# A change to a kernel

A Trainium2 kernel in raw Bass. Each change is traced through the code before it is run; then its result is given, and at the end why.

## The kernel

This version passes the check below. Parts that the changes do not touch are left out, as marked.

~~~python
from contextlib import ExitStack
import concourse.bass as bass
from concourse import mybir
P = 128
F32 = mybir.dt.float32
BF16 = mybir.dt.bfloat16
F16 = mybir.dt.float16
I32 = mybir.dt.int32
ALU = mybir.AluOpType
ACT = mybir.ActivationFunctionType
X = mybir.AxisListType.X
BIG = 1.0e30
# ... lines 13 to 16 left out
def graph_layers(nc, x, xT, src, dst, etype, w0, w1, W, WT, attn_src, attn_dst, out):
    N, D = x.shape
    E = src.shape[0]
    R = W.shape[0]
    H, HD = attn_src.shape
    DC = D // P
    NT = -(-N // P) + 1
# ... lines 24 to 27 left out
    B = P // H
    NB = -(-(ET + NT - 2) // B)
    STEPS = B * NB
    BLK = -(-STEPS // P)
# ... lines 32 to 34 left out
    RH = R * H
    AW = D + H
    KW = 2 * P + 2
    SLOTS = B + 1
    assert D == H * HD and B * H == P
    BK = NT // 2
# ... lines 41 to 60 stand in the diff
    step_tile_d = dram("step_tile_d", [KP], I32)
    y_d = dram("y_d", [NP_, D], F32)
    ha_d = dram("ha_d", [NP_ - P, R * AW], F32)
    x1_d = dram("x1_d", [NP_, D], F32)
    kl_d = dram("kl_d", [KP * H, KW], F32)
    near_d = dram("near_d", [KP * P], BF16)
# ... lines 67 to 72 stand in the diff
            return ctx.enter_context(nc.sbuf_tensor(name, shape, dt))
        def sem(name):
            return ctx.enter_context(nc.semaphore(name))
        nodes = sb("nodes", [P, NT * AW], F32)
        RW = 25600
        region = sb("region", [P, RW], F32)
# ... lines 79 to 83 left out
        ident = sb("ident", [P, P], F32)
        iota_row = sb("iota_row", [P, P], F32)
        iota_n = sb("iota_n", [P, SPAN], F32)
        pick = sb("pick", [P, H * SLOTS], F32)
        ones = sb("ones", [P, 1], F32)
        part = sb("part", [P, 1], F32)
# ... lines 90 to 92 left out
        bucket_row = sb("bucket_row", [1, KR], I32)
        wab = sb("wab", [P, DC, 2 * RH], F32)
        job_row = sb("job_row", [1, 32], I32)
        ps = ctx.enter_context(nc.psum_tensor("ps", [P, 8, 512], F32))
        def view(base, at, *shape):
            n = 1
            for s in shape:
                n *= s
            v = base[:, at:at + n]
            names = "abcd"[:len(shape)]
            if len(shape) > 1:
# ... lines 104 to 110 stand in the diff
        bt = view(region, 3 * KR, KR)
# ... lines 112 to 134 stand in the diff
                n *= d
            assert n % 2 == 0
# ... lines 137 to 157 stand in the diff
        o = 0
        y_idx = view(edge_z, o, COLS).bitcast(I32); o += COLS
# ... lines 160 to 163 left out
        misc = view(nodes, NT * D, NT * H)
        w_i = view(edge_z, o, KR).bitcast(I32); o += KR
        p_i = view(edge_z, o, KR).bitcast(I32); o += KR
        v_col = view(edge_z, o, KR).bitcast(I32); o += KR
# ... lines 168 to 197 left out
        b_f = misc[:, 88:96]
        acol = misc[:, 96:96 + 2 * DC].rearrange("p (a c) -> p a c", a=2)
        hsel = misc[:, 104:108]
        tmp4 = misc[:, 112:116]
# ... lines 202 to 213 stand in the diff
        h_out = view(region, o, R, AW); o += R * AW
# ... lines 215 to 271 left out
        moments_at = [view(region, o + 4 * h, 2, 2) for h in range(4)]; o += 16
# ... lines 273 to 280 stand in the diff
            hm_made lev_ps lev_in swept picked_made fore_made drop_made carry_kept peaked shifted factors fm_made fm_ps
# ... lines 282 to 289 stand in the diff
         b_made, prod_made, bsel_made, z_made, zl_made, turned, sloped, run_made, hm_made, lev_ps, lev_in, swept,
         picked_made, fore_made, drop_made, carry_kept, peaked, shifted, factors, fm_made, fm_ps, scaled, exps,
         w_turned, w_ready, aparts, sel_made, acc_zero, msgs, segs, added, den_made, rden_made, res_made, sum_made,
         x2_ps, fin_made) = [sem(n) for n in names]
        xt_in = [sem(f"xt_in{h}") for h in range(2)]
        y_stored = [sem(f"y_stored{h}") for h in range(2)]
        x1_kept = [sem(f"x1_kept{h}") for h in range(2)]
        near_in = [sem(f"near_in{h}") for h in range(2)]
        kl_in = [sem(f"kl_in{h}") for h in range(2)]
# ... lines 299 to 304 stand in the diff
        ds = bass.ds
# ... lines 306 to 313 stand in the diff
                    body(2 * i + n, n % 2, i + n // 2)
            if (end - first) % 2:
# ... lines 316 to 318 left out
        def in_batches(body):
            for i in range(-2, NB + 2):
# ... lines 321 to 326 stand in the diff
            else:
                eng.wait_ge(win_v, k - k // 4)
# ... lines 329 to 343 left out
        def _(v):
            n = [0]
            def do(ins):
# ... lines 347 to 357 stand in the diff
            do(v.tensor_copy(iota8[:, :], it_i[:, 0:R]))
            do(v.tensor_scalar(four_i, it_i[:, 0:P], PP // 2, PP // 2, ALU.logical_shift_right, ALU.logical_shift_left))
# ... lines 360 to 365 stand in the diff
            do(v.tensor_scalar(batch_first, batch_first, part[:, 0:1], None, ALU.is_gt))
            for b in range(BLK):
                last = v.tensor_scalar(kf[:, b:b + 1], part[:, 0:1], float(P * b), None, ALU.add)
            do(last)
            v.wait_ge(edges_in, 16 * 6)
# ... lines 371 to 379 stand in the diff
            v.scalar_tensor_tensor(out=v_row, in0=v_row, scalar=1.0, in1=inside, op0=ALU.add,
                                   op1=ALU.mult).then_inc(v_made, 1)
            v.wait_ge(v_made, 1)
# ... lines 383 to 388 left out
            for c in range(DC):
                for a in range(2):
                    last = v.tensor_scalar(blk[:, c, a * H + 4 * c:a * H + 4 * c + 4], hsel[:, 0:4],
                                           acol[:, a, c:c + 1], None, ALU.mult)
# ... lines 393 to 398 stand in the diff
            do(v.tensor_scalar(cols_i, cols_i, 7, None, ALU.logical_shift_right))
            do(v.tensor_copy(cols_f, cols_i))
# ... lines 401 to 407 left out
            do(v.tensor_tensor(col_end, col_at, cols_f, ALU.add))
            do(v.tensor_scalar(col_128, col_at, float(P), None, ALU.mult))
# ... lines 410 to 416 stand in the diff
            do(v.tensor_tensor(wd[:, 0, :], wins_to, new_f, ALU.subtract))
# ... lines 418 to 462 stand in the diff
            v.tensor_copy(w_h, w_i).then_inc(wp_made, 1)
            v.wait_ge(grids_made, 2)
            v.wait_ge(split_made, 4)
            v.wait_ge(wp_made, 4)
# ... lines 467 to 472 left out
            def values_of(k):
                v.wait_ge(at_made, k + 1)
                if k >= 3:
                    v.wait_ge(moved, k - 2)
                v.tensor_tensor(at[k % 3][:, 0, :, :, :], same[k % 2], rows_of(v_high, k, HC), ALU.mult).then_inc(at_filled, 1)
                v.tensor_tensor(at[k % 3][:, 1, :, :, :], same[k % 2], rows_of(v_low, k, HC), ALU.mult).then_inc(at_filled, 1)
            def windows_of(k):
# ... lines 480 to 494 stand in the diff
                if k + 1 < NBT:
                    places_of(k + 1)
# ... lines 497 to 503 stand in the diff
                    do(v.tensor_tensor(col_upto, col_end.unsqueeze(1).to_broadcast([P, BLK, BK]),
                                       kf[:, 0:BLK].unsqueeze(2).to_broadcast([P, BLK, BK]), ALU.is_gt))
# ... lines 506 to 509 left out
                if k == 3:
                    do(v.tensor_tensor(before[0:1, :, :], rank[0:1, :].unsqueeze(1).to_broadcast([1, BK, BK]),
                                       iota_row[0:1, 0:BK].unsqueeze(2).to_broadcast([1, BK, BK]), ALU.is_equal))
                    do(v.tensor_tensor(before[0:1, :, :], before[0:1, :, :],
# ... lines 514 to 523 stand in the diff
            v.tensor_scalar(y_local, cells_i, -1.0, None, ALU.add).then_inc(y_ready, 1)
            def pad_rows():
                for a, pad in enumerate((int(NO_NODE), 0, 0)):
                    v.memset(rows_i[:, a, FULL, :], pad).then_inc(pads_set, 1)
            def edge_rows():
                v.wait_ge(edges_in, 16 * 15)
                for a in range(3):
                    last = v.tensor_copy(rows_f[:, :, a * P:(a + 1) * P], rows_i[:, a, :, :])
# ... lines 532 to 900 left out
        def _(sp):
# ... lines 902 to 912 left out
            for a, arr in ((src_i, src), (dst_i, dst)):
                sp.dma_start(a[0:even, :], arr[0:even * KR].rearrange("(p e) -> p e", e=KR)).then_inc(edges_in, 16)
                sp.dma_start(a[even:FULLR, :],
                             arr[even * KR:FULLR * KR].rearrange("(p e) -> p e", e=KR)).then_inc(edges_in, 16)
# ... lines 917 to 922 stand in the diff
            for it in range(ITN):
                if it == 3:
                    sp.dma_start(w_nat, W.rearrange("r (c p) f -> p r c f", p=P)).then_inc(w_in, 16)
                if it + 2 < ITN:
                    load_chunk(it + 2)
# ... lines 928 to 933 stand in the diff
# ... lines 934 to 1062 left out
            sp.dma_start(out[(NT - 2) * P:N, :], fin[2 * ((ITN - 1) % 4)][0:N - (NT - 2) * P, :]).then_inc(stored[(ITN - 1) % 4], 16)
            for n in range(4):
                sp.wait_ge(stored[n], 32 * ((ITN + 2 - n) // 4) + (16 if n == (ITN - 1) % 4 else 0))
        @block.gpsimd
# ... lines 1067 to 1073 stand in the diff
                    g.wait_ge(segs0, 4 * (c - RING) + 4)
                for u in range(4):
                    k = 4 * c + u
                    g.indirect_dma_start(rows0[c % RING][:, u, :], None, y_d,
                                         bass.IndirectOffsetOnAxis(ap=y_idx[:, k:k + 1], axis=0),
                                         bounds_check=node_bound, oob_is_err=True).then_inc(gath0[c % RING], 16)
            def gather_step_rows():
                g.wait_ge(setup, SU["tiles"])
                g.wait_ge(rows_stored, 16)
                for b in range(BLK):
# ... lines 1084 to 1089 stand in the diff
            def inverse_deviation(t):
# ... lines 1091 to 1133 left out
        def _(a):
            def by_blocks(row):
                return row.rearrange("p (t b) -> p b t", b=BLK)
            def keep_products(tile):
                par, h = tile // 2 % 2, tile % 2
                a.wait_ge(y_ps, tile + 1)
                if tile >= 4 and h == 0:
# ... lines 1141 to 1170 stand in the diff
                    for c in range(DC):
                        a.copy(wab[:, c, 0:RH].rearrange("p (r h) -> p r h", r=R), wps[:, c, :, 0, :])
                        last = a.copy(wab[:, c, RH:2 * RH].rearrange("p (h r) -> p r h", r=R), wps[:, c, :, 1, :])
                    last.then_inc(sort_in, 1)
            a.copy(grid_p, iota_row[:, 0:HC].unsqueeze(2).to_broadcast([P, HC, 2])).then_inc(grids_made, 1)
# ... lines 1176 to 1215 stand in the diff
                    a.wait_ge(segs0, 4 * (c - SEL) + 4)
                for u in range(4):
                    last = a.activation(sel0[c % SEL][:, u, :], iota_n[:, :], ACT.Abs,
                                        bias=y_local[:, 4 * c + u:4 * c + u + 1], scale=-1.0)
# ... lines 1220 to 1334 left out
        def _(t):
# ... lines 1336 to 1340 left out
            def products(tile):
                it, h = tile // 2, tile % 2
                if h == 0:
                    t.wait_ge(xt_in[it % 2], 16 * (it // 2 + 1))
                if tile >= 2:
                    t.wait_ge(y_done, tile - 1)
                for c in range(DC):
                    mm = t.matmul(ps[:, tile % 2, :], lhsT=x_t[it % 2][:, c, h * P:(h + 1) * P], rhs=w01[:, c, :],
                                  start=(c == 0), stop=(c == DC - 1))
# ... lines 1350 to 1379 stand in the diff
                                mm = t.matmul(ps[:, 6, fc * 2 * RH + r * 2 * H:fc * 2 * RH + (r + 1) * 2 * H],
# ... lines 1381 to 1423 stand in the diff
                for u in range(4):
                    if c:
                        t.wait_ge(added0, 4 * (c - 1) + u + 1)
                    for h in range(2):
                        mm = t.matmul(ps[:, u, h * D:(h + 1) * D], lhsT=sel0[c % SEL][:, u, h * P:(h + 1) * P],
# ... lines 1429 to 1593 left out
~~~

## The check

Each version is built for the chip and then run in the instruction-level simulator with its race detector on. The run must end, and the outputs must be finite and agree with the reference within bounds. A version can fail by a data race, a semaphore race, a deadlock, NaN or inf, wrong values, a read of memory that it has not written, or a refusal by the build. The simulator fills memory that was never written with NaN and refuses most reads of bytes that still belong to an earlier tile. The race detector takes semaphore waits and drains, with what follows from them, as order. Queue order serves between TensorE's matmuls and transposes, except in the row-tile case below; on another engine it does not order a compute instruction's write after an earlier compute instruction's read, whatever the distance. It also counts as data races, when nothing orders them, two engines on one PSUM bank and 32-partition quadrant, reads included; two matmuls from different row tiles of one tiling mode into one bank and quadrant; and two Pool instructions in which different Q7 cores both read or both write the same 16 partitions, the cores being counted from each operand's start partition. A wait on an engine's compute instruction covers its earlier compute instructions. Most reads of SBUF or PSUM bytes last written under another tensor's name are refused, padding included.

## Change 1, to the kernel above

~~~diff
--- before.py
+++ after.py
@@ -41,20 +41,28 @@
     SPAN = 2 * P
     KR = BLK * P
     FULLR = E // KR
-    PP = 4
-    TB = PP * BLK
-    NBT = -(-(-(-E // KR)) // PP)
-    HC = P // 2
-    WW = (TB * P + BK * (2 * HC - 2)) // HC
+    PP = 2
+    TBG = PP * BLK
+    TB = 2 * TBG
+    NBT = -(-(-(-E // KR)) // (2 * PP))
+    NG2 = 2 * NBT
+    HC = P // 4
+    WW = (TBG * P + BK * (2 * HC - 2)) // HC
+    NPAIR = -(-BK // 2)
+    HIGH = 4096
+    NTAB = 3
     COLS = -(-((E + BK * (P - 1)) // P) // 8) * 8
     NG = COLS // 4
     RING = 5
     SEL = 3
-    OH = COLS // 2
-    MASKED = 18
-    EARLY = BK - MASKED
-    WIDE_AT, WAB_AT = 20, 28
+    OH = 4 * P
+    MASKED = 9
+    EARLY = 6
+    GOES_AT, WAB_AT, Q_AT = 20, 28, 35
+    WROWS = KR * P // HC
     assert WW <= P and COLS <= KR and OH <= 512 and E <= P * KR and NP_ * 512 < 2 ** 24
+    assert WW * HC < HIGH and HIGH * HIGH <= 2 ** 24 and KR < HIGH and COLS * P // HC + WW <= WROWS and NPAIR <= 16
+    assert OH < COLS <= 2 * OH and OH % 4 == 0 and NT - 1 - Q_AT <= NBT // 2 and 2 * NBT * PP <= P
     def dram(name, shape, dt):
         return nc.dram_tensor(name, shape, dt, kind="Internal").ap()
     edge_rows_d = dram("edge_rows_d", [KP, 4 * P], F32)
@@ -67,6 +75,7 @@
     last_d = dram("last_d", [1 + KP], F32)
     first_d = dram("first_d", [KP + 1], F32)
     whole_d = dram("whole_d", [2, KP], F32)
+    place_d = [dram(f"place{n}_d", [WROWS, HC], F32) for n in range(NTAB)]
     level_d = dram("level_d", [KP // B, 2 * H * SLOTS], F32)
     with ExitStack() as ctx:
         def sb(name, shape, dt):
@@ -104,7 +113,6 @@
                 v = v.rearrange(f"p ({' '.join(names)}) -> p {' '.join(names)}",
                                 **{k: s for k, s in zip(names, shape)})
             return v
-        GA = 13312
         src_i = view(region, 0, KR).bitcast(I32)
         dst_i = view(region, KR, KR).bitcast(I32)
         loc_i = view(region, 2 * KR, KR).bitcast(I32)
@@ -112,23 +120,34 @@
         v_row = view(region, 4 * KR, KR)
         q_row = view(region, 5 * KR, KR)
         inside = view(region, 6 * KR, KR)
+        zeros = view(region, 7 * KR, KR)
+        it_i = view(region, 8 * KR, KR).bitcast(I32)
         far = [view(region, (9 + n) * KR, KR) for n in range(2)]
         o = 11 * KR
+        pair, c_row = [view(region, o + KR * n, KR) for n in range(2)]; o += 2 * KR
+        pair_i, bit_i = pair.bitcast(I32), c_row.bitcast(I32)
         earlier, batch_first, batch_past = [view(region, o + P * n, P) for n in range(3)]; o += 3 * P
-        wide = view(region, o, 8 * PP, 2 * BK); o += 16 * PP * BK
-        jumps = view(region, o, 8 * PP, BK)
-        before = view(region, o, BK, BK)
-        col_upto = view(region, o + BK * BK, BLK, BK); o += 8 * PP * BK
-        assert BK * BK + BLK * BK <= 8 * PP * BK
-        cnt, cols_f, key, col_at, col_128, new_f, wins_to, base, start, rank, col_end = \
-            [view(region, o + BK * n, BK) for n in range(11)]; o += 11 * BK
+        before = view(region, o, BK, BK); o += BK * BK
+        col_of, col_upto = [view(region, o + BLK * BK * n, BLK, BK) for n in range(2)]; o += 2 * BLK * BK
+        cols_f, key, col_at, col_128, new_f, wins_to, base, rank, col_end = \
+            [view(region, o + BK * n, BK) for n in range(9)]; o += 9 * BK
         cols_i = view(region, o, BK).bitcast(I32); o += BK
         ends_i = view(region, o, 2, BK).bitcast(I32); o += 2 * BK
         ends_f = view(region, o, 2, BK); o += 2 * BK
         wd = view(region, o, 2, BK); o += 2 * BK
-        col_of = view(region, o, BLK, BK); o += BLK * BK
-        assert o <= GA and P // PP == 8 * PP
-        it_i = view(region, 8 * KR, KR).bitcast(I32)
+        cnt, start = [view(region, o + 2 * NPAIR * n, NPAIR, 2) for n in range(2)]; o += 4 * NPAIR
+        cnt_i = view(region, o, 2, NPAIR).bitcast(I32); o += 2 * NPAIR
+        cnt_all, start_all = [view(region, o + NPAIR * n, NPAIR) for n in range(2)]; o += 2 * NPAIR
+        midway = view(region, o, NPAIR); o += NPAIR
+        goes_row = view(region, o, WW); o += WW
+        goes_i = view(region, o, P).bitcast(I32); o += P
+        stage = [view(region, o + 2 * HC * n, 2, HC) for n in range(4)]; o += 8 * HC
+        o += o % 2
+        GA = o
+        shift_i = it_i
+        place_i = src_i
+        jumps = view(region, 0, WW, BK)
+        assert WW * BK <= 3 * KR
         def view16(base, at, *shape):
             n = 1
             for d in shape:
@@ -137,21 +156,19 @@
             flat = base[:, at:at + n // 2].bitcast(F16)
             names = "abcd"[:len(shape)]
             return flat.rearrange(f"p ({' '.join(names)}) -> p {' '.join(names)}", **{k: d for k, d in zip(names, shape)})
-        S_c = [view16(region, COLS // 2 * n, COLS) for n in range(2)]
-        halves = [view16(region, 2 * KR + 2 * HC * n, 2, 2, HC) for n in range(2)]
+        table = [view(region, 2 * n * KR, KR) for n in range(NTAB)]
         part_i = view(region, 2 * KR, KR).bitcast(I32)
         v_high, v_low = [view16(region, KR + KR // 2 * n, KR) for n in range(2)]
         same = [view16(region, 3 * KR + HC * TB // 2 * n, TB // 2, HC, 2) for n in range(2)]
         w_h, p_h = [view16(region, 5 * KR + KR // 2 * n, KR) for n in range(2)]
         grid_p = view16(region, 6 * KR, HC, 2)
-        grid_w = view16(region, 7 * KR, WW, 2)
-        assert HC * TB <= 2 * KR and TB % 2 == 0 and HC <= KR and WW <= KR and COLS <= KR and 4 * HC <= KR
+        grid_w = view16(region, 6 * KR + HC, WW, 2)
+        assert HC * TB <= KR and TB % 4 == 0 and HC + WW <= KR and NTAB <= 3
         q_i = view(region, 9 * KR, KR).bitcast(I32)
         w_f = view(region, 10 * KR, KR)
-        masks = [view(region, GA + KR // 2 * t, KR // 2).bitcast(BF16) for t in range(BK)]
-        iota_c = view(region, RW - COLS, COLS)
-        cells_i = iota_c.bitcast(I32)
-        assert BK * KR // 2 <= RW - GA - COLS and 2 * COLS <= 2 * KR
+        masks = [view(region, GA + KR // 2 * t, KR // 2).bitcast(BF16) for t in range(NPAIR)]
+        cells_i = view(region, RW - COLS, COLS).bitcast(I32)
+        assert GA + NPAIR * KR // 2 <= RW - COLS
         win = [view16(region, GA, TB, WW)] + [view16(region, GA + TB * WW // 2 * n, TB // 2, WW, 2) for n in range(1, 4)]
         at = [view16(region, GA + 2 * TB * WW + TB * HC * n, 2, TB // 2, HC, 2) for n in range(3)]
         assert GA + 2 * TB * WW + 3 * TB * HC <= RW - COLS
@@ -202,12 +219,7 @@
         four_i = misc[:, 128:256].bitcast(I32)
         pt_i = misc[:, 256:257].bitcast(I32)
         blk = misc[:, 264:264 + DC * 2 * H].rearrange("p (c n) -> p c n", c=DC)
-        goes_f = misc[:, 192:192 + 8 * PP]
-        goes_i = misc[:, 224:224 + 8 * PP].bitcast(I32)
-        col_i = misc[:, 296:296 + 8 * PP].bitcast(I32)
-        odd_i = misc[:, 328:328 + 8 * PP].bitcast(I32)
-        goes_col = misc[:, 360:360 + 8 * PP]
-        sides = misc[:, 128:128 + 16 * PP].rearrange("p (s k) -> p s k", s=2)
+        center, minus_one = misc[:, 360:361], misc[:, 361:362]
         o = prep_end
         wT_sb = view(region, o, DC, R * D); o += DC * R * D
         x_two = [view(region, o + 2 * D * h, 2, D) for h in range(2)]; o += 4 * D
@@ -273,8 +285,8 @@
         veps_at = [view(region, o + 2 * h, 2) for h in range(4)]; o += 8
         rstd_at = [view(region, o + 2 * h, 2) for h in range(4)]; o += 8
         names = """pads_set edges_in acol_in w_in iotas setup sort_ps sort_in y_ps y_done y_kept bt_made masked counted v_made
-            wd_made cells_made scans summed wp_made split_made grids_made at_made at_filled win_v win_a moved halves_made s_near s_made
-            o_ps y_ready segs0 sel0_near sel0_made added0 pool_turns rows_stored firsts_made step_rows steps_stored
+            goes_made cells_made scans summed wp_made split_made grids_made at_made at_filled win_v win_a moved staged s_near
+            cells_ps y_ready segs0 sel0_near sel0_made added0 pool_turns rows_stored firsts_made step_rows steps_stored
             tables_ps tables_out local_out lasts_io near_kept firsts_io kl_kept links_io links_made wT_in relu_made
             stats_made stats_seen aggr_made veps_made rstd_made xn_made xt_ps xts_made unit_made unit_copied h_stored jobs_made
             begun mask_made st_near st_made b_made prod_made bsel_made z_made zl_made turned sloped run_made
@@ -282,8 +294,8 @@
             scaled exps w_turned w_ready aparts sel_made acc_zero msgs segs added den_made rden_made res_made sum_made
             x2_ps fin_made""".split()
         (pads_set, edges_in, acol_in, w_in, iotas, setup, sort_ps, sort_in, y_ps, y_done, y_kept, bt_made, masked,
-         counted, v_made, wd_made, cells_made, scans, summed, wp_made, split_made, grids_made, at_made, at_filled, win_v, win_a, moved,
-         halves_made, s_near, s_made, o_ps, y_ready, segs0, sel0_near, sel0_made, added0, pool_turns, rows_stored,
+         counted, v_made, goes_made, cells_made, scans, summed, wp_made, split_made, grids_made, at_made, at_filled, win_v, win_a, moved,
+         staged, s_near, cells_ps, y_ready, segs0, sel0_near, sel0_made, added0, pool_turns, rows_stored,
          firsts_made, step_rows, steps_stored, tables_ps, tables_out, local_out, lasts_io, near_kept, firsts_io,
          kl_kept, links_io, links_made, wT_in, relu_made, stats_made, stats_seen, aggr_made, veps_made, rstd_made,
          xn_made, xt_ps, xts_made, unit_made, unit_copied, h_stored, jobs_made, begun, mask_made, st_near, st_made,
@@ -299,6 +311,8 @@
         links_in = [sem(f"links_in{h}") for h in range(2)]
         x1_in = [sem(f"x1_in{h}") for h in range(8)]
         stored = [sem(f"stored{h}") for h in range(4)]
+        placed = [sem(f"placed{n}") for n in range(NTAB)]
+        table_in = [sem(f"table_in{h}") for h in range(2)]
         gath0 = [sem(f"gath_first{s}") for s in range(RING)]
         gath = [[sem(f"gath{s}{q}") for q in range(4)] for s in range(4)]
         block = ctx.enter_context(nc.Block())
@@ -306,8 +320,9 @@
         ITN = NT // 2
         assert NT % 2 == 0
         SU = {}
-        PS = {"counts": 1, "v": 2, "wide": 2, "wab": 7, "q": 8, "bucket": 9}
-        IN = {"v": 2, "wide": 6, "wab": 7, "q": 9, "w_f": 10, "bucket": 12, "cells": 12}
+        PS = {"counts": 1, "v": 2, "goes": 3, "wab": 4, "q": 5, "bucket": 6}
+        IN = {"v": 2, "goes": 3, "wab": 4, "q": 6, "w_f": 7, "bucket": 9, "cells": 9}
+        CELLS = [(0, OH), (OH, COLS)]
         def in_pairs(eng, first, end, body):
             with eng.Fori(0, (end - first) // 2) as i:
                 for n in range(first, first + 2):
@@ -321,6 +336,8 @@
                 body(i)
         def on_scalar(k):
             return k % 4 == 0
+        def y_tile_at(k):
+            return Q_AT + k // 2 + 1 if k % 2 and Q_AT + k // 2 + 1 < NT else None
         def window_ready(eng, k):
             if on_scalar(k):
                 eng.wait_ge(win_a, k // 4 + 1)
@@ -347,11 +364,10 @@
                 n[0] += 1
                 ins.then_inc(setup, 1)
                 v.wait_ge(setup, n[0])
-            v.memset(src_i, NT * P).then_inc(pads_set, 1)
+            v.memset(src_i, (2 * NPAIR + 2) * SPAN).then_inc(pads_set, 1)
             v.memset(dst_i, 0).then_inc(pads_set, 1)
             v.memset(minus_half[:, :], -0.5).then_inc(pads_set, 1)
             v.wait_ge(iotas, 2)
-            do(v.tensor_copy(iota_c, it_i[:, 0:COLS]))
             do(v.tensor_copy(iota_row[:, :], it_i[:, 0:P]))
             do(v.tensor_copy(iota_n[:, :], it_i[:, 0:SPAN]))
             do(v.tensor_copy(part[:, :], pt_i))
@@ -360,6 +376,11 @@
             SU["iotas"] = n[0]
             do(v.tensor_scalar(ident[:, :], iota_row[:, :], part[:, 0:1], None, ALU.is_equal))
             do(v.memset(ones[:, :], 1.0))
+            do(v.memset(center, HIGH * 1.5 - 0.5))
+            do(v.memset(minus_one, -1.0))
+            do(v.memset(start, 0.0))
+            do(v.tensor_scalar(midway, iota_row[:, 0:NPAIR], 2.0, 0.75, ALU.mult, ALU.add))
+            SU["midway"] = n[0]
             do(v.tensor_scalar(earlier, iota_row[:, :], part[:, 0:1], None, ALU.is_gt))
             do(v.tensor_copy(batch_first, four_i))
             do(v.tensor_scalar(batch_past, batch_first, float(PP), part[:, 0:1], ALU.add, ALU.is_gt))
@@ -371,9 +392,20 @@
             do(v.tensor_scalar(loc_i, src_i, 8, None, ALU.logical_shift_right))
             v.tensor_copy(bt, loc_i).then_inc(bt_made, 1)
             v.wait_ge(bt_made, 1)
+            do(v.tensor_scalar(bit_i, loc_i, 1, None, ALU.bitwise_and))
+            do(v.tensor_scalar(pair_i, src_i, 9, None, ALU.logical_shift_right))
+            do(v.tensor_scalar(shift_i, bit_i, 12.0, None, ALU.mult))
+            do(v.tensor_scalar(c_row, bit_i, float(HIGH - 1), 1.0, ALU.mult, ALU.add))
+            do(v.tensor_copy(pair, pair_i))
             for t in range(MASKED):
-                v.tensor_scalar(masks[t], bt, float(t), 0.0, ALU.is_equal, ALU.add,
-                                accum_out=cnt[:, t:t + 1]).then_inc(masked, 1)
+                v.scalar_tensor_tensor(out=masks[t], in0=pair, scalar=float(t), in1=c_row, op0=ALU.is_equal, op1=ALU.mult,
+                                       accum_out=cnt_all[:, t:t + 1]).then_inc(masked, 1)
+            v.wait_ge(masked, MASKED)
+            v.wait_ge(counted, NPAIR - MASKED)
+            do(v.tensor_copy(cnt_i[:, 0, :], cnt_all))
+            do(v.tensor_scalar(cnt_i[:, 1, :], cnt_i[:, 0, :], 12, None, ALU.logical_shift_right))
+            do(v.tensor_scalar(cnt_i[:, 0, :], cnt_i[:, 0, :], HIGH - 1, None, ALU.bitwise_and))
+            v.tensor_copy(cnt, cnt_i.rearrange("p b t -> p t b")).then_inc(counted, 1)
             do(v.tensor_scalar(loc_i, src_i, SPAN - 1, None, ALU.bitwise_and))
             do(v.scalar_tensor_tensor(out=v_row, in0=dst_i, scalar=512.0, in1=loc_i, op0=ALU.mult, op1=ALU.add))
             do(v.tensor_scalar(inside, bt, float(BK), None, ALU.is_lt))
@@ -393,6 +425,7 @@
             do(last)
             SU["blk"] = n[0]
             v.wait_ge(sort_ps, PS["counts"])
+            starts = start.rearrange("p t b -> p (t b)")[:, 0:BK]
             before_p, first_p, past_p, total_p = [ps[:, 7, BK * k:BK * (k + 1)] for k in range(4)]
             each = ones[:, 0:1].to_broadcast([P, BK])
             do(v.tensor_scalar(cols_i, total_p, float(P - 1), None, ALU.add))
@@ -410,7 +443,7 @@
             do(v.tensor_tensor(ends_i[:, 0, :], first_p, col_128, ALU.add))
             do(v.scalar_tensor_tensor(out=ends_i[:, 1, :], in0=past_p, scalar=float(HC - 1), in1=col_128,
                                       op0=ALU.add, op1=ALU.add))
-            do(v.tensor_scalar(ends_i, ends_i, 6, None, ALU.logical_shift_right))
+            do(v.tensor_scalar(ends_i, ends_i, 5, None, ALU.logical_shift_right))
             do(v.tensor_copy(ends_f, ends_i))
             do(v.tensor_tensor(new_f, ends_f[:, 1, :], ends_f[:, 0, :], ALU.subtract))
             do(v.tensor_tensor_scan(wins_to, each, new_f, 0.0, ALU.mult, ALU.add))
@@ -418,45 +451,47 @@
             do(v.tensor_tensor(base, ends_f[:, 0, :], wd[:, 0, :], ALU.subtract))
             do(v.tensor_copy(wd[:, 1, :], base))
             do(v.tensor_tensor(wd[:, 1, 1:BK], base[:, 1:BK], base[:, 0:BK - 1], ALU.subtract))
-            do(v.scalar_tensor_tensor(out=start, in0=base, scalar=float(-HC), in1=before_p, op0=ALU.mult, op1=ALU.add))
-            do(v.scalar_tensor_tensor(out=start, in0=start, scalar=-1.0, in1=col_128, op0=ALU.add, op1=ALU.add))
-            SU["wd"] = n[0]
-            v.wait_ge(masked, MASKED)
-            v.wait_ge(counted, BK - MASKED)
+            do(v.scalar_tensor_tensor(out=starts, in0=base, scalar=float(-HC), in1=before_p, op0=ALU.mult, op1=ALU.add))
+            do(v.tensor_tensor(starts, starts, col_128, ALU.add))
+            do(v.scalar_tensor_tensor(out=start_all, in0=start[:, :, 1], scalar=float(HIGH), in1=start[:, :, 0],
+                                      op0=ALU.mult, op1=ALU.add))
             v.memset(q_row, 0.0).then_inc(summed, 1)
             def put(t):
                 v.wait_ge(scans, t + 1)
                 v.wait_ge(summed, t + 1)
                 v.copy_predicated(q_row, masks[t].bitcast(mybir.dt.int16), ranks[t % 2]).then_inc(summed, 1)
             ranks = [ps[:, 2 + 2 * n:4 + 2 * n, :].rearrange("p b n -> p (b n)")[:, 0:KR] for n in range(2)]
-            for t in range(BK):
+            for t in range(NPAIR):
                 if t == 1:
                     v.wait_ge(sort_in, IN["v"])
                 if t >= 2:
                     v.wait_ge(summed, t)
-                v.tensor_tensor_scan(ranks[t % 2], ones[:, 0:1].to_broadcast([P, KR]), masks[t], start[:, t:t + 1],
+                v.tensor_tensor_scan(ranks[t % 2], ones[:, 0:1].to_broadcast([P, KR]), masks[t], start_all[:, t:t + 1],
                                      ALU.mult, ALU.add).then_inc(scans, 1)
                 if t >= 1:
                     put(t - 1)
-            put(BK - 1)
-            v.wait_ge(sort_in, IN["wide"])
-            do(v.scalar_tensor_tensor(out=jumps, in0=wide[:, :, 0:BK], scalar=part[:, 0:1], in1=wide[:, :, BK:2 * BK],
-                                      op0=ALU.is_le, op1=ALU.mult))
-            do(v.tensor_reduce(goes_f, jumps, X, ALU.add))
-            do(v.tensor_scalar(goes_i, goes_f, part[:, 0:1], None, ALU.add))
-            do(v.tensor_scalar(col_i, goes_i, 1, None, ALU.logical_shift_right))
-            do(v.tensor_scalar(odd_i, goes_i, 1, None, ALU.bitwise_and))
-            do(v.tensor_copy(goes_col, col_i))
-            SU["goes"] = n[0]
-            do(v.tensor_copy(sides[:, 1, :], odd_i))
-            do(v.tensor_scalar(sides[:, 0, :], sides[:, 1, :], -1.0, 1.0, ALU.mult, ALU.add))
-            v.tensor_scalar(part_i, v_col, 11, 4, ALU.logical_shift_right, ALU.logical_shift_left).then_inc(split_made, 1)
-            v.tensor_scalar(v_col, v_col, 2047, None, ALU.bitwise_and).then_inc(split_made, 1)
-            v.wait_ge(split_made, 2)
-            v.tensor_copy(v_high, part_i).then_inc(split_made, 1)
-            v.tensor_scalar(v_low, v_col, 2.0 ** -7, None, ALU.mult).then_inc(split_made, 1)
+                if t == 1:
+                    v.tensor_tensor(jumps, iota_row[:, 0:WW].unsqueeze(2).to_broadcast([P, WW, BK]),
+                                    wd[:, 0, :].unsqueeze(1).to_broadcast([P, WW, BK]), ALU.is_ge).then_inc(goes_made, 1)
+                if t == NPAIR // 2:
+                    v.wait_ge(goes_made, 2)
+                    do(v.tensor_reduce(goes_row, jumps, X, ALU.add))
+                    v.tensor_tensor(goes_row, goes_row, iota_row[:, 0:WW], ALU.add).then_inc(goes_made, 1)
+                if t == NPAIR // 2 + 1:
+                    v.tensor_scalar(part_i, v_col, 11, 4, ALU.logical_shift_right, ALU.logical_shift_left).then_inc(split_made, 1)
+                    v.tensor_scalar(v_col, v_col, 2047, None, ALU.bitwise_and).then_inc(split_made, 1)
+                if t == NPAIR // 2 + 2:
+                    v.wait_ge(split_made, 2)
+                    v.tensor_copy(v_high, part_i).then_inc(split_made, 1)
+                    v.tensor_scalar(v_low, v_col, 2.0 ** -7, None, ALU.mult).then_inc(split_made, 1)
+            put(NPAIR - 1)
+            v.wait_ge(summed, NPAIR + 1)
+            do(v.tensor_copy(place_i, q_row))
+            do(v.tensor_tensor(place_i, place_i, shift_i, ALU.logical_shift_right))
+            do(v.tensor_scalar(place_i, place_i, HIGH - 1, None, ALU.bitwise_and))
+            v.tensor_copy(q_row, place_i).then_inc(summed, 1)
             v.wait_ge(sort_in, IN["q"])
-            v.tensor_scalar(w_i, q_i, 6, None, ALU.logical_shift_right).then_inc(wp_made, 1)
+            v.tensor_scalar(w_i, q_i, 5, None, ALU.logical_shift_right).then_inc(wp_made, 1)
             v.tensor_scalar(p_i, q_i, HC - 1, None, ALU.bitwise_and).then_inc(wp_made, 1)
             v.wait_ge(wp_made, 2)
             v.tensor_copy(p_h, p_i).then_inc(wp_made, 1)
@@ -480,15 +515,14 @@
                 if k >= 4:
                     v.wait_ge(moved, k - 3)
                 v.tensor_tensor(win[k % 4], grid(grid_w, WW), rows_of(w_h, k, WW), ALU.is_equal).then_inc(win_v, 1)
-            def halves_of(k):
+            def stage_of(k):
                 v.wait_ge(moved, k + 1)
-                if k >= 2:
-                    v.wait_ge(o_ps, k - 1)
-                v.tensor_tensor(halves[k % 2][0:WW, :, :, :],
-                                ps[0:WW, 2 + k % 2, 0:2 * HC].rearrange("p (v n) -> p v n", v=2).unsqueeze(2)
-                                .to_broadcast([WW, 2, 2, HC]),
-                                sides[0:WW, :, k].unsqueeze(1).unsqueeze(3).to_broadcast([WW, 2, 2, HC]),
-                                ALU.mult).then_inc(halves_made, 1)
+                if k >= 4:
+                    for n in range(2 * k - 8, 2 * k - 6):
+                        v.wait_ge(placed[n % NTAB], 16 * (n // NTAB + 1))
+                v.tensor_reduce(stage[k % 4][0:WW, :, :],
+                                ps[0:WW, 2 + k % 2, 0:4 * HC].rearrange("p (s v n) -> p s n v", s=2, v=2),
+                                X, ALU.add).then_inc(staged, 1)
             places_of(0)
             for k in range(NBT):
                 values_of(k)
@@ -497,7 +531,7 @@
                 if k + 1 < NBT and not on_scalar(k + 1):
                     windows_of(k + 1)
                 if k:
-                    halves_of(k - 1)
+                    stage_of(k - 1)
                 if k == 1:
                     do(v.tensor_tensor(col_of, col_at.unsqueeze(1).to_broadcast([P, BLK, BK]),
                                        kf[:, 0:BLK].unsqueeze(2).to_broadcast([P, BLK, BK]), ALU.is_le))
@@ -514,10 +548,18 @@
                                        iota_row[0:1, 0:BK].unsqueeze(1).to_broadcast([1, BK, BK]), ALU.mult))
                     do(v.tensor_reduce(key[0:1, :], before[0:1, :, :], X, ALU.add))
                     v.tensor_copy(job_row[0:1, 0:BK], key[0:1, :]).then_inc(jobs_made, 1)
-            halves_of(NBT - 1)
-            for h in range(2):
+            stage_of(NBT - 1)
+            for h, (first, end) in enumerate(CELLS):
+                end = min(-(-end // P) * P, KR)
+                v.wait_ge(table_in[h], 16 * NTAB)
+                for m in range(1, NTAB):
+                    last = v.tensor_tensor(table[0][:, first:end], table[0][:, first:end], table[m][:, first:end], ALU.add)
+                    if m < NTAB - 1:
+                        do(last)
+                last.then_inc(cells_made, 1)
+            for h, (first, end) in enumerate(CELLS):
                 v.wait_ge(sort_in, IN["cells"] + h + 1)
-                v.tensor_scalar(y_idx[:, h * OH:(h + 1) * OH], cells_i[:, h * OH:(h + 1) * OH], 9, None,
+                v.tensor_scalar(y_idx[:, first:end], cells_i[:, first:end], 9, None,
                                 ALU.logical_shift_right).then_inc(y_ready, 1)
             v.wait_ge(y_ready, 2)
             do(v.tensor_scalar(cells_i, cells_i, 511, None, ALU.bitwise_and))
@@ -917,6 +959,10 @@
                 sp.dma_start(a[FULLR:FULLR + 1, 0:E - FULLR * KR],
                              arr[FULLR * KR:E].rearrange("(p e) -> p e", p=1)).then_inc(edges_in, 16)
             load_chunk(1)
+            sp.wait_ge(iotas, 3)
+            sp.wait_ge(w_in, 32)
+            for n in range(NTAB):
+                sp.dma_start(place_d[n].rearrange("(p w) e -> p (w e)", p=P), zeros).then_inc(w_in, 16)
             for a, att in enumerate((attn_src, attn_dst)):
                 sp.dma_start(acol[:, a, :], att.rearrange("h d -> (h d)").rearrange("(c p) -> p c", p=P),
                              allow_slow_non_contiguous=True).then_inc(acol_in, 16)
@@ -928,6 +974,14 @@
                 sp.wait_ge(y_kept, 2 * it + 2)
                 sp.dma_start(y_d[2 * it * P:2 * it * P + 2 * P, :].rearrange("(t p) n -> p t n", p=P),
                              y_two[it % 2]).then_inc(y_stored[it % 2], 16)
+            for n in range(NTAB):
+                sp.wait_ge(placed[n], 16 * ((NG2 - n + NTAB - 1) // NTAB))
+            for h, (first, end) in enumerate(CELLS):
+                end = min(-(-end // P) * P, KR)
+                for n in range(NTAB):
+                    sp.dma_start(table[n][:, first:end].rearrange("c (b s) -> c b s", s=P),
+                                 place_d[n].rearrange("(b c w) e -> c b (w e)", c=P, w=P // HC)
+                                 [:, first // P:end // P, :]).then_inc(table_in[h], 16)
             sp.wait_ge(pads_set, 6)
             for a, arr in enumerate((dst, src, etype)):
                 sp.dma_start(rows_i[:, a, 0:FULL, :],
@@ -1067,7 +1121,9 @@
         def _(g):
             g.iota(it_i, [[1, KR]], base=0, channel_multiplier=0).then_inc(iotas, 1)
             g.iota(pt_i, [[0, 1]], base=0, channel_multiplier=1).then_inc(iotas, 1)
+            g.memset(zeros, 0.0).then_inc(iotas, 1)
             node_bound = g.snap(g.to_reg(NP_ - 1))
+            place_bound = g.snap(g.to_reg(WROWS - 1))
             row_bound = g.snap(g.to_reg((NP_ - P) * R - 1))
             def gather_columns(c):
                 if c >= RING:
@@ -1084,6 +1140,21 @@
                     g.indirect_dma_start(step_f[:, b, :], None, edge_rows_d,
                                          bass.IndirectOffsetOnAxis(ap=i_i[:, b:b + 1], axis=0),
                                          bounds_check=KP - 1, oob_is_err=True).then_inc(step_rows, 16)
+            g.wait_ge(goes_made, 1)
+            g.tensor_tensor(jumps, jumps, wd[:, 1, :].unsqueeze(1).to_broadcast([P, WW, BK]), ALU.mult).then_inc(goes_made, 1)
+            def place(n):
+                if n == 0:
+                    g.wait_ge(sort_in, IN["goes"])
+                    g.wait_ge(w_in, 16 * (NTAB + 3))
+                if n % 2 == 0:
+                    g.wait_ge(staged, n // 2 + 1)
+                if n >= NTAB:
+                    g.wait_ge(placed[n % NTAB], 16 * (n // NTAB))
+                g.indirect_dma_start(place_d[n % NTAB], bass.IndirectOffsetOnAxis(ap=goes_i[0:WW, PP * n:PP * n + 1], axis=0),
+                                     stage[n // 2 % 4][0:WW, n % 2, :], None, bounds_check=place_bound, oob_is_err=True,
+                                     compute_op=ALU.add).then_inc(placed[n % NTAB], 16)
+            for n in range(NG2):
+                place(n)
             for h in range(2):
                 g.wait_ge(y_stored[h], 16 * ((ITN + 1 - h) // 2))
             g.wait_ge(y_ready, 1)
@@ -1141,30 +1212,31 @@
                     a.wait_ge(y_stored[par], 16 * ((tile // 2 - 2) // 2 + 1))
                 a.copy(y_two[par][:, h, :], ps[:, tile % 2, 0:D]).then_inc(y_kept, 1)
                 a.copy(sums0[:, tile * D:(tile + 1) * D], ps[:, tile % 2, D:2 * D]).then_inc(y_done, 1)
+            near_turns = [0]
             keep_products(0)
-            a.wait_ge(setup, SU["iotas"])
+            a.wait_ge(setup, SU["midway"])
             a.wait_ge(bt_made, 1)
-            for t in range(MASKED, BK):
+            for t in range(MASKED, NPAIR):
                 k = t - MASKED
                 if k >= 2:
                     a.wait_ge(counted, k - 1)
-                a.activation(far[k % 2], bt, ACT.Abs, bias=iota_row[:, t:t + 1], scale=-1.0).then_inc(s_near, 1)
-                a.wait_ge(s_near, k + 1)
-                a.activation(masks[t], far[k % 2], ACT.Relu, bias=ones[:, 0:1], scale=-1.0,
-                             accum_out=cnt[:, t:t + 1]).then_inc(counted, 1)
-                if k + 1 < EARLY:
-                    keep_products(k + 1)
+                a.activation(far[k % 2], bt, ACT.Abs, bias=midway[:, t:t + 1], scale=-1.0).then_inc(s_near, 1)
+                near_turns[0] += 1
+                a.wait_ge(s_near, near_turns[0])
+                a.activation(masks[t], far[k % 2], ACT.Relu, bias=center, scale=float(2 - 2 * HIGH),
+                             accum_out=cnt_all[:, t:t + 1]).then_inc(counted, 1)
+                keep_products(k + 1)
+            for tile in range(NPAIR - MASKED + 1, EARLY):
+                keep_products(tile)
             a.wait_ge(sort_ps, PS["v"])
             for n, blocks in enumerate((slice(0, 4), slice(4, BLK))):
                 a.copy(by_blocks(v_col)[:, blocks, :],
                        ps[:, 4 + n, 0:(blocks.stop - blocks.start) * P].rearrange("p (b t) -> p b t", t=P)).then_inc(sort_in, 1)
-            for tile in range(EARLY, NT):
+            for tile in range(EARLY, Q_AT + 1):
                 keep_products(tile)
-                if tile == WIDE_AT:
-                    for n in range(4):
-                        a.wait_ge(sort_ps, PS["wide"] + n + 1)
-                        a.copy(wide[:, 8 * n:8 * n + 8, :],
-                               ps[:, 6 + n % 2, 0:16 * BK].rearrange("p (k n) -> p k n", k=8)).then_inc(sort_in, 1)
+                if tile == GOES_AT:
+                    a.wait_ge(sort_ps, PS["goes"])
+                    a.copy(goes_i[0:WW, :], ps[0:WW, 7, P:2 * P]).then_inc(sort_in, 1)
                 if tile == WAB_AT:
                     a.wait_ge(sort_ps, PS["wab"])
                     wps = ps[:, 6, 0:DC * 2 * RH].rearrange("p (c r a h) -> p c r a h", c=DC, r=R, a=2)
@@ -1176,40 +1248,38 @@
             a.copy(grid_w, iota_row[:, 0:WW].unsqueeze(2).to_broadcast([P, WW, 2])).then_inc(grids_made, 1)
             a.wait_ge(sort_ps, PS["q"])
             for n, blocks in enumerate((slice(0, 4), slice(4, BLK))):
-                a.copy(by_blocks(q_i)[:, blocks, :],
-                       ps[:, 6 + n, 0:(blocks.stop - blocks.start) * P].rearrange("p (b t) -> p b t", t=P)).then_inc(sort_in, 1)
+                a.activation(by_blocks(q_i)[:, blocks, :],
+                             ps[:, 6 + n, 0:(blocks.stop - blocks.start) * P].rearrange("p (b t) -> p b t", t=P),
+                             ACT.Relu, bias=minus_one).then_inc(sort_in, 1)
             a.wait_ge(wp_made, 2)
             a.copy(w_f, w_i).then_inc(sort_in, 1)
             a.wait_ge(sort_in, IN["w_f"])
-            def windows_of(k):
-                if k >= 4:
+            def windows_of(k, first, end):
+                if k >= 4 and first == 0:
                     a.wait_ge(moved, k - 3)
                 to = win[k % 4]
-                for j in range(TB):
+                for j in range(first, end):
                     last = a.activation(to[:, j, :], iota_row[:, 0:WW], ACT.Abs, bias=w_f[:, TB * k + j:TB * k + j + 1],
                                         scale=-1.0)
-                last.then_inc(s_near, 1)
-                a.wait_ge(s_near, BK - MASKED + k // 4 + 1 + max(k - 2, 0))
-                a.activation(to, to, ACT.Relu, bias=ones[:, 0:1], scale=-1.0).then_inc(win_a, 1)
-            def columns_of(k):
-                if k >= 2:
-                    a.wait_ge(o_ps, k - 1)
-                a.activation(S_c[k % 2], iota_c, ACT.Abs, bias=goes_col[:, k:k + 1], scale=-1.0).then_inc(s_near, 1)
-                a.wait_ge(s_near, BK - MASKED + k + 1 + (k + 6) // 4)
-                a.activation(S_c[k % 2], S_c[k % 2], ACT.Relu, bias=ones[:, 0:1], scale=-1.0).then_inc(s_made, 1)
-            a.wait_ge(setup, SU["goes"])
-            windows_of(0)
+                if end == TB:
+                    last.then_inc(s_near, 1)
+                    near_turns[0] += 1
+                    a.wait_ge(s_near, near_turns[0])
+                    a.activation(to, to, ACT.Relu, bias=ones[:, 0:1], scale=-1.0).then_inc(win_a, 1)
+            windows_of(0, 0, TB)
             for k in range(NBT):
-                columns_of(k)
-                if k % 4 == 1 and k + 3 < NBT:
-                    windows_of(k + 3)
+                ahead = k // 4 * 4 + 4
+                if ahead < NBT:
+                    windows_of(ahead, TBG // 2 * (k % 4), TBG // 2 * (k % 4) + TBG // 2)
+                if y_tile_at(k) is not None:
+                    keep_products(y_tile_at(k))
                 if k == 2:
                     a.wait_ge(sort_ps, PS["bucket"])
-                    a.copy(bucket_row[0:1, 0:512], ps[0:1, 0, :]).then_inc(sort_in, 1)
-                    a.copy(bucket_row[0:1, 512:KR], ps[0:1, 1, 0:KR - 512]).then_inc(sort_in, 1)
-            a.wait_ge(o_ps, NBT)
-            for h in range(2):
-                a.activation(cells_i[:, h * OH:(h + 1) * OH], ps[:, 4 + h, 0:OH], ACT.Copy, scale=128.0).then_inc(sort_in, 1)
+                    a.copy(bucket_row[0:1, 0:512], ps[0:1, 4, :]).then_inc(sort_in, 1)
+                    a.copy(bucket_row[0:1, 512:KR], ps[0:1, 5, 0:KR - 512]).then_inc(sort_in, 1)
+            for h, (first, end) in enumerate(CELLS):
+                a.wait_ge(cells_ps, h + 1)
+                a.activation(cells_i[:, first:end], ps[:, 4 + h, 0:end - first], ACT.Copy, scale=128.0).then_inc(sort_in, 1)
             a.wait_ge(y_ready, 3)
             def column_one_hots(c):
                 if c >= SEL:
@@ -1350,30 +1420,21 @@
                 mm.then_inc(y_ps, 1)
             for tile in range(EARLY):
                 products(tile)
-            t.wait_ge(masked, MASKED)
-            t.wait_ge(counted, BK - MASKED)
+            t.wait_ge(counted, NPAIR - MASKED + 1)
             for n, lhsT in enumerate((earlier, batch_first, batch_past, ones[:, 0:1].to_broadcast([P, P]))):
-                mm = t.matmul(ps[:, 7, BK * n:BK * n + BK], lhsT=lhsT, rhs=cnt, start=True, stop=True)
+                mm = t.matmul(ps[:, 7, BK * n:BK * n + BK], lhsT=lhsT,
+                              rhs=cnt.rearrange("p t b -> p (t b)")[:, 0:BK], start=True, stop=True)
             mm.then_inc(sort_ps, 1)
             t.wait_ge(v_made, 1)
             turn_rows(v_row, 4).then_inc(sort_ps, 1)
-            for tile in range(EARLY, NT):
+            for tile in range(EARLY, Q_AT + 1):
                 products(tile)
-                if tile == WIDE_AT:
-                    t.wait_ge(setup, SU["wd"])
-                    t.wait_ge(sort_in, IN["v"])
-                    for n in range(4):
-                        if n >= 2:
-                            t.wait_ge(sort_in, IN["v"] + n - 1)
-                        for k in range(8 * n, 8 * n + 8):
-                            mm = t.matmul(ps[:, 6 + n % 2, 2 * BK * (k - 8 * n):2 * BK * (k - 8 * n) + 2 * BK],
-                                          lhsT=ident[:, PP * k:PP * k + 1].to_broadcast([P, P]),
-                                          rhs=wd.rearrange("p a n -> p (a n)"), start=True, stop=True)
-                        mm.then_inc(sort_ps, 1)
+                if tile == GOES_AT:
+                    t.wait_ge(goes_made, 3)
+                    t.transpose(ps[0:WW, 7, P:2 * P], goes_row, ident[:, :]).then_inc(sort_ps, 1)
                 if tile == WAB_AT:
-                    t.wait_ge(sort_in, IN["wide"])
                     t.wait_ge(setup, SU["blk"])
-                    t.wait_ge(w_in, 48)
+                    t.wait_ge(w_in, 16 * (NTAB + 3))
                     for fc in range(DC):
                         for r in range(R):
                             for c in range(DC):
@@ -1381,43 +1442,39 @@
                                               lhsT=w_nat[:, r, c, fc * P:(fc + 1) * P], rhs=blk[:, c, :],
                                               start=(c == 0), stop=(c == DC - 1))
                     mm.then_inc(sort_ps, 1)
-            t.wait_ge(summed, BK + 1)
+            t.wait_ge(summed, NPAIR + 2)
             t.wait_ge(sort_in, IN["wab"])
             turn_rows(q_row, 6).then_inc(sort_ps, 1)
             def move(k):
                 t.wait_ge(at_filled, 2 * k + 2)
                 window_ready(t, k)
                 if k >= 2:
-                    t.wait_ge(halves_made, k - 1)
+                    t.wait_ge(staged, k - 1)
                 else:
                     t.wait_ge(sort_in, IN["v"])
                 for j in range(TB):
-                    mm = t.matmul(ps[0:WW, 2 + k % 2, 0:2 * HC], lhsT=win[k % 4][:, j, :] if on_scalar(k) else win[k % 4][:, j // 2, :, j % 2],
+                    mm = t.matmul(ps[0:WW, 2 + k % 2, j // TBG * 2 * HC:j // TBG * 2 * HC + 2 * HC],
+                                  lhsT=win[k % 4][:, j, :] if on_scalar(k) else win[k % 4][:, j // 2, :, j % 2],
                                   rhs=at[k % 3][:, :, j // 2, :, j % 2],
-                                  start=(j == 0), stop=(j == TB - 1))
+                                  start=(j % TBG == 0), stop=(j % TBG == TBG - 1))
                 mm.then_inc(moved, 1)
-            def settle(k):
-                t.wait_ge(halves_made, k + 1)
-                t.wait_ge(s_made, k + 1)
-                for n in range(2):
-                    for h in range(2):
-                        mm = t.matmul(ps[:, 4 + h, 0:OH], lhsT=halves[k % 2][0:WW, n, :, :].rearrange("p s n -> p (s n)"),
-                                      rhs=S_c[k % 2][0:WW, h * OH:(h + 1) * OH], start=(k == 0 and n == 0),
-                                      stop=(k == NBT - 1 and n == 1))
-                mm.then_inc(o_ps, 1)
             for k in range(NBT):
                 move(k)
+                if y_tile_at(k) is not None:
+                    products(y_tile_at(k))
                 if k == 1:
                     t.wait_ge(setup, SU["bucket"])
-                    t.wait_ge(y_done, NT)
                     for b in range(BLK):
-                        mm = t.matmul(ps[0:1, b // 4, (b % 4) * P:(b % 4) * P + P], lhsT=b_f[:, b:b + 1], rhs=ident[:, :],
+                        mm = t.matmul(ps[0:1, 4 + b // 4, (b % 4) * P:(b % 4) * P + P], lhsT=b_f[:, b:b + 1], rhs=ident[:, :],
                                       start=True, stop=True)
                     mm.then_inc(sort_ps, 1)
-                if k:
-                    settle(k - 1)
-            settle(NBT - 1)
             t.wait_ge(sort_in, IN["bucket"])
+            for h, (first, end) in enumerate(CELLS):
+                t.wait_ge(cells_made, h + 1)
+                for b in range(first // P, -(-end // P)):
+                    mm = t.transpose(ps[:, 4 + h, b * P - first:b * P - first + P], table[0][:, b * P:b * P + P], ident[:, :])
+                mm.then_inc(cells_ps, 1)
+            t.wait_ge(y_done, NT)
             def sum_columns(c):
                 t.wait_ge(gath0[c % RING], 64 * (c // RING + 1))
                 t.wait_ge(sel0_made, c + 1)
~~~

### Trace

1. Hunks in order.
- Constants: PP 4→2, groups TBG=PP·BLK, TB=2·TBG, HC 64→32, NPAIR, HIGH=4096, three tables; new `place_d` DRAM tensors.
- Region layout: `zeros`, `pair`, `c_row`, `stage`, `goes_row`, `goes_i`; `jumps` at 0, `table[n]` at 2nKR, GA now computed; `misc` gets `center`, `minus_one`.
- Semaphores goes_made, staged, cells_ps, placed, table_in; PS/IN renumbered.
- Vector: paired masks and counts, paired scans, jumps/goes, staging, table sums, y_idx.
- SP: zero fills, table loads. Pool: zeros, jumps multiply, accumulating scatter.
- ScalarE: pair masks, q minus 1, window pieces, late y tiles. TensorE: goes transpose, two groups per move, late y tiles, table transposes.

2. Sizes. N and E are not printed. `blk` ending where the old `col_i` began (296) gives DC·2H=32, so H=8 for DC=2. The old `misc` reached 392 ≤ 8·NT, so NT≥49. EARLY=6 fits NPAIR=13, so a consistent sample is NT=50, BK=25, KR=896, BLK=7, E=100000, NBT=28, COLS=808. Then WW=(1792+1550)//32=104, WROWS=3584, and 3232+104 ≤ 3584. Late tiles: 49−35=14 ≤ 14. `jumps`: 2600 ≤ 2688.

3. Space. 11KR=9856, plus 1792, 384, 625, 350, 225, 175, then 52+26+26+13, then 104+128+256 gives GA=14012 words. Masks end at 14012+13·448=19836; windows and `at` end at 22524; both are below 24792.

4. Pair masks. Vector: (pair==t)·c_row with c_row 1 or 4096, exact in bf16. ScalarE: bt=2t is 0.75 from `midway`, and 6143.5−6142.5=1; bt=2t+1 gives 6143.5−2047.5=4096; the nearest outsider, at 1.25, is negative. Row sums hold two counts, each at most 896<4096. `c_row` overwrites `bit_i` in place after `do` has closed the read for `shift_i`. The printed lines do not spell out the reduction of `accum_out` on scalar_tensor_tensor; a sum is what the unpacking needs.

5. Are `counted` values ambiguous? ScalarE raises it to 4, vector waits for 4 and then makes it 5, and TensorE waits for 5. `far` reuse waits `counted, k - 1`, which covers Relu k−2. ScalarE keeps tiles 1..4 inside the loop, then tile 5; TensorE supplies tiles 0..5 before its wait. No cycle.

6. Scans. `start_all` is start1·4096+start0. Each start is (before+col_128)−32·base, at least 0, and start plus count stays within WW·32=3328<4096; the packed state is below 2^24, so fp32 is exact. Shifting by 0 or 12 and masking recovers the rank, which begins at 1; Relu with `minus_one` makes it zero-based. Padding has bt=2·NPAIR+2, pair 14, no mask, q=0 and v=0, so it adds nothing. `put` waits scans t+1 and scan t waits summed t: at t=2, summed 2 means put(0) is finished. Banks 2–3 and 4–5 are guarded by IN["v"].

7. Goes. Vector writes `jumps` (goes_made 1), Pool multiplies (2), vector at t=6 waits 2, reduces under `do`, then adds w (3). `part_i` and `v_high` overwrite `jumps` only at t=7 and 8, after that `do`. At t=7 `part_i` reads `v_col`, and the next instruction rewrites it with no wait between. The two lines stand unchanged in the base but moved, and there too nothing lies between them, so moving adds no hazard; the check evidently tolerates that pair in the base.

8. The transpose puts goes in bank 7, columns 128–255. Vector's count reads in bank 7 precede start_all and are covered by goes_made 3. ScalarE copies it (sort_in 3) before wab (4); `turn_rows(q_row, 6)` waits 4. IN: q 6, w_f 7, bucket 9, which match the increments.

9. Scatter. Are indices unique? base changes by ends0 of the next bucket minus ends1 of this one, but each bucket's windows stay in its own whole columns, and windows left over run past the last bucket, whose key puts it in the highest columns; so no index repeats and all stay in bounds. place(n) waits the earlier DMA on the same table, as the Trainium skill's DMA page demands for accumulates on shared bytes. w_in: 32+48+16=96=16·6, so zeroing has landed. SP waits 32 before adding, so earlier waits of 32 keep their meaning.

10. Staging. Slot k%4 is rewritten after placed for n=2k−8 and 2k−7; k=4 waits n=0 and 1. Two groups share bank 2+k%2: j=0..13 completes before j=14's start flag. The PSUM page says that flag clears bits, not data, so the first sum stays. move(k) waits staged k−1, which frees the bank from stage k−2.

11. Windows and late tiles. At k=0 ScalarE waits moved 1, then fills j 0..6 of window 4; k=3 fills 21..27 and finishes it before move(4). y_tile_at gives 36 at k=1 and 49 at k=27. TensorE issues move(k) before the tile, and ScalarE's `keep_products` waits for that tile. Bucket goes to banks 4–5, after summed and before the cells transposes, which wait IN["bucket"]. SP waits no later than these y tiles. No cycle.

12. Tables. Final placed waits: 56 scatters give 19, 19, 18. Position is column·128+slot, so `(b c w) e -> c b (w e)` puts column b·128+c on partition c, and each transpose gives [slot, column]. Halves are 0–512 and 512–896, in banks 4 and 5; COLS−512=296 are read. Sums wait 48 per half, with `do` between the adds.

13. Does early gathering hit live table data? Pool starts after y_ready 1, when TensorE may still be transposing `table[0][:,512:896]`. The place of `rows0` is in left-out lines, as are those of `x_t` and `y_two`, now live later. No printed line shows an overlap.

14. Weighing. Counts, banks, semaphore values and index bounds agree on the traced trips. The riskiest new access is the accumulating scatter, closed by `g.wait_ge(placed[n % NTAB], 16 * (n // NTAB))`. What remains is unseen placement of buffers, which would show as a data race. The forecast is a pass.

Verdict before the run: it passes the check (chance of passing: 71 in 100).

### Result

The version passed the check. It also gave the right result on a Trainium2 chip.

## Why change 1 passed

A near version was refused by the build:

~~~text
AssertionError: tensor_tensor on nc.gpsimd: is_ge with in0 dt.float32, in1 dt.float32 and out dt.float32 has no Pool-engine datapath: with a floating-point out the Pool engine runs only pow, or add, subtract and mult on floating-point inputs (neuron-cc: NCC_IBIR766 "the Pool engine only supports pow/add/subtract/mult for float TensorTensor", or NCC_IXCG966 / NCC_IXCG083 when in0 is a 32- or 64-bit integer); use nc.vector.tensor_tensor
  line 1646, in kernel: graph_layers(nc, out=out, **aps)
  line 1117, in graph_layers: @block.gpsimd
  line 1141, in _: g.tensor_tensor(jumps, iota_row[:, 0:WW].unsqueeze(2).to_broadcast([P, WW, BK]),
~~~

From that version to this one (the hunks that bear on the fault; 6 others are left out):

~~~diff
--- before.py
+++ after.py
@@ -472,4 +471,7 @@
                 if t >= 1:
                     put(t - 1)
+                if t == 1:
+                    v.tensor_tensor(jumps, iota_row[:, 0:WW].unsqueeze(2).to_broadcast([P, WW, BK]),
+                                    wd[:, 0, :].unsqueeze(1).to_broadcast([P, WW, BK]), ALU.is_ge).then_inc(goes_made, 1)
                 if t == NPAIR // 2:
                     v.wait_ge(goes_made, 2)
@@ -1138,7 +1141,4 @@
                                          bass.IndirectOffsetOnAxis(ap=i_i[:, b:b + 1], axis=0),
                                          bounds_check=KP - 1, oob_is_err=True).then_inc(step_rows, 16)
-            g.wait_ge(setup, SU["wd"])
-            g.tensor_tensor(jumps, iota_row[:, 0:WW].unsqueeze(2).to_broadcast([P, WW, BK]),
-                            wd[:, 0, :].unsqueeze(1).to_broadcast([P, WW, BK]), ALU.is_ge).then_inc(goes_made, 1)
             g.wait_ge(goes_made, 1)
             g.tensor_tensor(jumps, jumps, wd[:, 1, :].unsqueeze(1).to_broadcast([P, WW, BK]), ALU.mult).then_inc(goes_made, 1)
~~~

The rule comes from the build message: with a floating-point out, Pool's `tensor_tensor` runs only pow, or add, subtract and mult on floating-point inputs. The change gives Pool one such operand pair, so its operator has to be on that list.

The near version issued the comparison on `g` with `ALU.is_ge`, all three dtypes float32. The message names exactly that operator, and says "use nc.vector.tensor_tensor". This version does so: vector runs `ALU.is_ge` inside `if t == 1:`, and Pool keeps only `g.tensor_tensor(jumps, jumps, ... ALU.mult)`, an operator on the allowed list.

The move keeps the order. Vector's comparison raises `goes_made` to 1; Pool's `g.wait_ge(goes_made, 1)` holds the multiply, and the wait covers vector's earlier writes of `wd`. Pool raises it to 2, and vector's `v.wait_ge(goes_made, 2)` precedes the reduction. `jumps` starts at word 0 of `region`, over `src_i`, `dst_i` and `loc_i`; vector's last printed reads of them come before the scans.

The operands start at partition 0, so each Q7 core keeps its own 16 partitions. The build stopped the near version, so its values are not run.

The trace in hindsight. Step 7 followed the handoff but only noted "Pool multiplies (2)" and never tested the operator against Pool's float list. Step 14 named the scatter as riskiest; the near run shows nothing about that.

Step 6 is false in "Banks 2–3 and 4–5 are guarded by IN["v"]": the wait stands at t=1, so scan 0 writes banks 2–3 before it; only 4–5 are guarded. Step 7 is true of `part_i` and `v_high` but leaves out other writes over `jumps`: `v_low` at t=8, and later `do(v.tensor_copy(place_i, q_row))` on words 0 to 895, both harmlessly after the reduction.

Step 2's sizes are a sample; step 13 rested on left-out lines, and the pass settles its doubt for the check. It also settles step 7's unwaited `v_col` pair there.

To carry over. When elementwise work moves onto Pool, check each `tensor_tensor` operator with its dtypes: for a floating-point out the message allows only pow, add, subtract and mult, so a `tensor_tensor` comparison with such an out must stay on vector and hand its result over by semaphore.
